# A change to a kernel

A Trainium2 kernel in raw Bass. Each change is traced through the code before it is run; then its result is given, and at the end why.

## The inputs

From the reference program:

~~~python
kernel_name = 'mk_cond_resid_d2_seqx_r4_969e3c'
~~~

The reference program's inputs, by name, type and shape:

~~~text
x: float32 [2, 1024, 256]
fside_Bx8_0: float32 [2, 8]
condB_sharedgateprob: float32 [2]
itok_B_0_2: int32 [2]
L0_cond_Wg: float32 [8, 256, 1024]
L0_cond_Wu: float32 [8, 256, 1024]
L0_cond_Wd: float32 [8, 1024, 256]
L0_cond_Sg: float32 [256, 1024]
L0_cond_Su: float32 [256, 1024]
L0_cond_Sd: float32 [1024, 256]
L1_cond_W1: float32 [256, 64]
L1_cond_b1: float32 [64]
L1_cond_v: float32 [64]
~~~

## The kernel

This version passes the check below. Parts that the changes do not touch are left out, as marked.

~~~python
import itertools
from contextlib import ExitStack
from math import prod
import concourse.bass as bass
from concourse import mybir
F32 = mybir.dt.float32
F32R = mybir.dt.float32r
I32 = mybir.dt.int32
ALU = mybir.AluOpType
ACT = mybir.ActivationFunctionType
AX_X = mybir.AxisListType.X
P = 128
# ... lines 13 to 16 left out
NP = 7
def cond_resid_kernel(nc, x, fside, shared_gate, prompt_type, Wg, Wu, Wd, Sg, Su, Sd, W1, b1, v, out):
    B, S, D = x.shape
    E, _, F = Wg.shape
    A = W1.shape[1]
    KD = D // P
    NT = S // BANK
# ... lines 24 to 26 left out
    PAIR = 2
    LAG = 2
    HB = LAG + 1
    WR = 3
    DR = 3
    DN = 8
    RAWS = 2
# ... lines 34 to 42 left out
    NU = len(uses)
# ... lines 44 to 50 left out
    round_at = {n - WR: n for n in range(WR, NU)}
    x_dram = x.rearrange("b (h j p) d -> b h p j d", p=P, j=PIECE)
    out_dram = out.rearrange("b (h j p) d -> b h p j d", p=P, j=PIECE)
    with ExitStack() as ctx:
# ... lines 55 to 86 left out
        w0_parts = place("w0_parts", [P, 2, NP - 2, P], F32R, l1_at[1])
# ... lines 88 to 95 left out
        raw = place("raw", [P, RAWS, 8, PAIR * P], F32, work_at)
# ... lines 97 to 134 left out
        zero = sb("zero", [P, 1])
        warm = sb("warm", [P, 1])
        ident = sb("ident", [P, P])
        before = sb("before", [P, P])
        after = sb("after", [P, P])
# ... lines 140 to 211 left out
        wq_kept = nc.dram_tensor("wq_kept", [NU, P, 2, NP, P], F32, kind="Internal").ap()
# ... lines 213 to 216 left out
        e_ps = bank("e_ps")
        v_both = banks("v_both", 2)
# ... lines 219 to 230 left out
        xT_done = sem("xT_done")
        xT_copied = sem("xT_copied")
        xT_own = sem("xT_own")
        s_done = [sem(f"s_done{b}") for b in range(B)]
        w0_stored = sem("w0_stored")
        xs_hi_done = [sem(f"xs_hi_done{b}") for b in range(B)]
        xs_split = [sem(f"xs_split{b}") for b in range(B)]
        staged_g = [sem(f"staged_g{s}") for s in range(RAWS)]
        staged_u = [sem(f"staged_u{s}") for s in range(RAWS)]
# ... lines 240 to 246 left out
        t_step = sem("t_step")
        gu0_hi_done = sem("gu0_hi_done")
        gu0_split = sem("gu0_split")
# ... lines 250 to 258 left out
        p_done = {q: sem(f"p{q}_done") for q in range(1, NP + 1)}
        seeded = sem("seeded")
# ... lines 261 to 351 left out
        X1 = [g_ps, v_ps[1], g_ps, e_ps]
        COL = e_ps[:, 0:NJ]
        ROW = [ps[:, 0:P] for ps in (g_ps, acc[0][NT - 1])]
        BLK = [ps[:, 0:NJ] for ps in (e_ps, v_ps[0])]
        MAXB = [[e_ps, e_ps], [acc[d][NT - 1] for d in range(KD)]]
# ... lines 357 to 370 left out
        LAST = [[g_ps[:], v_ps[0]], [acc[0][1], e_ps[:]]]
        ATT = [[e_ps[:]], [acc[1][1][:, 0:BANK // 2], acc[1][0][:, 0:BANK // 2]]]
# ... lines 373 to 382 left out
        def home(q, p):
            return c_hi[q][p % len(c_hi[q])][:], c_lo[q][p % len(c_lo[q])][:]
        CONST_STEPS = 6 + 6 + 12 + 4 + 6 + 6 + 2 + B * (6 + 6 + 3)
        SQ = {5: 0, 7: 1, 6: 2, 3: 3}
        X1_AT = 20
# ... lines 388 to 393 stand in the diff
            return s_tmp[SQ[q]][:]
        def x_source(b, q):
            if q in SQ:
                return sum_of(b, q)
            t, k = BLOCK[q]
# ... lines 399 to 402 left out
        def load_w(queue, m, w, tiles, rows, sem):
            e, f = uses[m * PAIR]
            n = len(tiles)
            s, at, cols = m % RAWS, tiles[0] * P, slice((f + tiles[0]) * P, (f + tiles[0] + n) * P)
            queue.dma_start(raw[:, s, rows, at:at + n * P],
                            w[e % E][:, cols].rearrange("(k p) f -> p k f", p=P)).then_inc(sem, 16)
        def load_gu(queue, m):
            g, u = (Wg, Wu) if uses[m * PAIR][0] < E else ([Sg], [Su])
            load_w(queue, m, g, range(PAIR), slice(1, 3), staged_g[m % RAWS])
            load_w(queue, m, u, range(PAIR), slice(0, 4, 3), staged_u[m % RAWS])
        MOVES = list(itertools.product(range(KD), range(P // CUT), range(P // CUT)))
        def move_x1(queue, b, n):
            k, a, c = MOVES[n]
            cols = slice(k * P + a * CUT, k * P + (a + 1) * CUT)
# ... lines 417 to 425 left out
        def load_x_cut(queue, k, a):
            rows = slice(a * CUT, (a + 1) * CUT)
# ... lines 428 to 430 left out
        def _(sp):
# ... lines 432 to 434 left out
            load_w(sp, 0, Wg, (1,), slice(1, 3), staged_g[0])
            load_w(sp, 0, Wu, (1,), slice(0, 4, 3), staged_u[0])
            for i in range(NJ // PIECE):
                sp.wait_ge(x_loaded[i], 16)
            load_gu(sp, 1)
            sp.dma_start(probs[:], fside.unsqueeze(0).broadcast_to([P, B, E])).then_inc(gates_loaded, 16)
            sp.dma_start(sg[:], shared_gate.unsqueeze(0).broadcast_to([P, B])).then_inc(gates_loaded, 16)
            load_d(sp, 0)
            load_d(sp, 1)
            sp.dma_start(ptype_i[:], prompt_type.unsqueeze(0).broadcast_to([P, B])).then_inc(l1_loaded, 16)
            sp.dma_start(W1_sb[:], W1.rearrange("(k p) a -> p k a", p=P)).then_inc(l1_loaded, 16)
            for t in range(NT):
                sp.dma_start(b1_sb[t * A:(t + 1) * A, :], b1.unsqueeze(1)).then_inc(l1_loaded, 16)
                sp.dma_start(v_sb[t * A:(t + 1) * A, t:t + 1], v.unsqueeze(1)).then_inc(l1_loaded, 16)
# ... lines 449 to 452 left out
                sp.dma_start(wd_kept[k], wd[:, k % DR].bitcast(F32)).then_inc(wd_stored[k % DR], 16)
            for n in range(NU):
                m = n // PAIR + RAWS
                if n == 0:
                    sp.wait_ge(gu0_split, 1)
# ... lines 458 to 470 stand in the diff
                        load_x_cut(sp, k, n - 4)
                if n % PAIR == 0 and n // PAIR >= KEEP:
                    keep_d(n // PAIR - KEEP)
            def fetch_d(p):
                k = SP0 + p
# ... lines 476 to 482 left out
            for n in range(NU):
# ... lines 484 to 489 left out
                if n == 0:
                    sp.wait_ge(w0_stored, 16)
                sp.dma_start(wq[:, i % WR].bitcast(F32), wq_kept[n]).then_inc(wq_fetched[i % WR], 16)
# ... lines 493 to 508 left out
        def _(pool):
# ... lines 510 to 515 left out
            def t_made(ins):
                t_steps[0] += 1
                ins.then_inc(t_step, 1)
                pool.wait_ge(t_step, t_steps[0])
            nc.gpsimd.memset(zero[:], 0.0).then_inc(ones_ready, 1)
# ... lines 521 to 524 left out
            def split(src, hi, lo, n, hi_done, hi_count, lo_done):
                nc.gpsimd.tensor_tensor(hi, src, zero[:, 0:1].unsqueeze(2).broadcast_to([P, n, P]),
                                        ALU.add).then_inc(hi_done, 1)
                pool.wait_ge(hi_done, hi_count)
                nc.gpsimd.tensor_tensor(lo, src, hi.bitcast(F32), ALU.subtract).then_inc(lo_done, 1)
            def combine(s, cols):
                w = raw[:, s, :, cols]
                n = cols.stop - cols.start
                t_made(nc.gpsimd.tensor_tensor(w[:, 4:6, :], w[:, 1:4:2, :],
                                               w[:, 0:1, :].broadcast_to([P, 2, n]), ALU.subtract))
                t_made(nc.gpsimd.tensor_tensor(w[:, 6, :], w[:, 3, :], w[:, 4, :], ALU.add))
                t_made(nc.gpsimd.tensor_tensor(w[:, 7, :], w[:, 2, :], w[:, 6, :], ALU.subtract))
            def split_d(n):
                if n == 0:
                    pool.wait_ge(staged_d[0], 16)
                own = slice(n * KD, (n + 1) * KD)
                hi, lo = wd[:, 0, 0, own, :], wd[:, 0, 1, own, :]
                nc.gpsimd.tensor_tensor(hi, raw_d[0][:, own, :], zero[:, 0:1].unsqueeze(2).broadcast_to([P, KD, P]),
                                        ALU.add).then_inc(d_hi_done, 1)
                pool.wait_ge(d_hi_done, n + 1)
                nc.gpsimd.tensor_tensor(lo, raw_d[0][:, own, :], hi.bitcast(F32), ALU.subtract).then_inc(d_split, 1)
            def rest_d(k):
                own = slice(0, PAIR * KD)
                pool.wait_ge(d_hi_done, PAIR + k)
                nc.gpsimd.tensor_tensor(wd[:, k % DR, 1, own, :], raw_d[k % RAWD][:, own, :],
                                        wd[:, k % DR, 0, own, :].bitcast(F32), ALU.subtract).then_inc(d_split, PAIR)
            td_steps = [0]
            def sums_d(k):
# ... lines 553 to 557 left out
                td_made(nc.gpsimd.tensor_tensor(w[:, 4:6, :], w[:, 1:4:2, :], w[:, 0:2, :], ALU.subtract))
                td_made(nc.gpsimd.tensor_tensor(w[:, 6, :], w[:, 3, :], w[:, 4, :], ALU.subtract))
                td_made(nc.gpsimd.tensor_tensor(w[:, 7, :], w[:, 2, :], w[:, 6, :], ALU.subtract))
            def rest_td(k):
                pool.wait_ge(td_hi_done, k + 1)
# ... lines 563 to 583 stand in the diff
                                                  pattern=[[sign, P]], channel_multiplier=-sign))
                const(nc.gpsimd.iota(lane_i[:], pattern=[[0, 1]], base=0, channel_multiplier=1))
                const(nc.gpsimd.iota(to_i[:], pattern=[[1, NJ]], base=0, channel_multiplier=0))
                const(nc.gpsimd.tensor_copy(lane[:], lane_i[:]))
                const(nc.gpsimd.tensor_copy(to[:], to_i[:]))
            def lanes():
                for at in LANES[1:]:
                    const(nc.gpsimd.tensor_scalar(lane[at:at + LANE, :], lane[at:at + LANE, :], -float(at), None, ALU.add))
# ... lines 592 to 594 left out
            def lane_parts():
                for k in range(3):
                    const(nc.gpsimd.tensor_tensor(lane[:], lane[:], lane_at[:, k:k + 1], ALU.subtract))
            def lane_signs():
                const(nc.gpsimd.tensor_scalar(first_lane[:], lane_at[:, 0:1], -1.0 / NJ, 1.0, ALU.mult, ALU.add))
                for low, sign, k in ((low_sum, sum_sign, 0), (low_carry, carry_sign, 1)):
                    const(nc.gpsimd.tensor_scalar(low[:], lane_at[:, k:k + 1], lane_at[:, k + 1:k + 2], 1.0 / NJ,
                                                  ALU.subtract, ALU.mult))
                    const(nc.gpsimd.tensor_scalar(sign[:], low[:], -2.0, 1.0, ALU.mult, ALU.add))
# ... lines 604 to 612 left out
            def flags():
# ... lines 614 to 617 left out
                const(nc.gpsimd.tensor_scalar(w_before[:], is_post[:], -1.0, 1.0, ALU.mult, ALU.add))
                const(nc.gpsimd.tensor_scalar(w_after[:], is_pre[:], -1.0, 1.0, ALU.mult, ALU.add))
                const(nc.gpsimd.tensor_tensor(w_self[:], is_pre[:], is_post[:], ALU.add))
            def biases():
                for flag, w in ((f_before, w_before), (f_after, w_after), (f_self, w_self)):
                    const(nc.gpsimd.tensor_scalar(flag[:], w[:], 1.0, -NEG_INF, ALU.subtract, ALU.mult))
                const(nc.gpsimd.tensor_tensor(cnt_slope[:], w_before[:], w_after[:], ALU.subtract))
                const(nc.gpsimd.tensor_scalar(cnt_rest[:], w_after[:], float(S - 1), None, ALU.mult))
                const(nc.gpsimd.tensor_tensor(cnt_rest[:], cnt_rest[:], w_self[:], ALU.add))
            def mask_of(b):
                one = slice(b, b + 1)
                const(nc.gpsimd.tensor_scalar(cnt[:, b, :], pos[:], cnt_slope[:, one], cnt_rest[:, one],
                                              ALU.mult, ALU.add))
                const(nc.gpsimd.tensor_scalar(mask[:, b, :], ident[:], w_self[:, one], None, ALU.mult))
                const(nc.gpsimd.tensor_scalar(mask_part[:], before[:], w_before[:, one], None, ALU.mult))
                const(nc.gpsimd.tensor_tensor(mask[:, b, :], mask[:, b, :], mask_part[:], ALU.add))
            def mask_after(b):
                const(nc.gpsimd.tensor_scalar(mask_part[:], after[:], w_after[:, b:b + 1], None, ALU.mult))
                const(nc.gpsimd.tensor_tensor(mask[:, b, :], mask[:, b, :], mask_part[:], ALU.add))
            def block_masks(b):
                one = slice(b, b + 1)
                for m, one_way, other_way in ((blk_mask, blk_before, blk_after), (blk_mask_to, blk_after, blk_before)):
                    const(nc.gpsimd.tensor_scalar(m[:, b, :], one_way[:], w_before[:, one], None, ALU.mult))
                    const(nc.gpsimd.tensor_scalar(blk_part[:], other_way[:], w_after[:, one], None, ALU.mult))
                    const(nc.gpsimd.tensor_tensor(m[:, b, :], m[:, b, :], blk_part[:], ALU.add))
            def mask_ends(b):
                for m in (mask[:, b, :], blk_mask[:, b, :], blk_mask_to[:, b, :]):
                    const(nc.gpsimd.tensor_scalar(m, m, 1.0, -NEG_INF, ALU.subtract, ALU.mult))
            def wide_mask():
                const(nc.gpsimd.tensor_copy(ident_r[:], ident[:]))
                const(nc.gpsimd.tensor_tensor(mask_wide[:], mask[:, 1, :].unsqueeze(1).broadcast_to([P, BANK // P, P]),
                                              zero[:, 0:1].unsqueeze(2).broadcast_to([P, BANK // P, P]), ALU.add))
            def make_gates():
                pool.wait_ge(gates_loaded, 2 * 16)
                nc.gpsimd.tensor_scalar(sg_rest[:], sg[:], -1.0, 1.0, ALU.mult, ALU.add).then_inc(gate_step, 1)
                nc.gpsimd.tensor_copy(gates[:, :, E:NEXP], sg[:].unsqueeze(2)).then_inc(gate_step, 1)
# ... lines 654 to 668 stand in the diff
                if n % PAIR == 0:
                    if k >= 1:
                        rest_d(k)
                    if k >= 1:
                        rest_td(k - 1)
# ... lines 674 to 680 left out
            def rest_carry(b, n):
                half = slice(n * BANK, (n + 1) * BANK)
                pool.wait_ge(carry_exp, b * NJ + (n + 1) * BANK // P)
                nc.gpsimd.tensor_tensor(carry_low[b][:], carry[b][:, half], low_carry[:, 0:1].broadcast_to([P, BANK]),
# ... lines 685 to 687 left out
                nc.gpsimd.tensor_tensor(carry_r[b][:, half], carry_low[b][:], carry_r[b][:, half].bitcast(F32),
                                        ALU.add).then_inc(carry_done, 1)
            def sums_h(p):
# ... lines 691 to 696 left out
                nc.gpsimd.tensor_tensor(s3[:], a_own[:], a21[p % 2][:], ALU.subtract).then_inc(sum_made["s3"], 1)
                pool.wait_ge(sum_made["s3"], p + 1)
                pool.wait_ge(h_done[1], i + 2)
                nc.gpsimd.tensor_tensor(a21[p % 2][:], a21[p % 2][:], a_own[:], ALU.add).then_inc(sum_made["s1"], 1)
                pool.wait_ge(c_split["s3"], p + 1)
                nc.gpsimd.tensor_tensor(s3[:], a_own[:], s3[:], ALU.subtract).then_inc(sum_made["s2"], 1)
# ... lines 703 to 705 left out
                nc.gpsimd.tensor_tensor(a12[:], a12[:], s3[:], ALU.subtract).then_inc(sum_made["s4"], 1)
            def join():
                joins = [0]
                def joined_to(d, t, src):
                    dst = xT[:, 1, d, t * BANK:(t + 1) * BANK]
                    joins[0] += 1
                    nc.gpsimd.tensor_tensor(dst, dst, src, ALU.add).then_inc(joined, 1)
# ... lines 713 to 720 left out
            def split_x1(n, part):
                two = slice(n * JB, (n + 1) * JB)
                if part == 0:
                    nc.gpsimd.tensor_tensor(x1_hi[:, two, :], x1[0][:, two, :],
                                            zero[:, 0:1].unsqueeze(2).broadcast_to([P, JB, XA]),
                                            ALU.add).then_inc(x1_rounded, 1)
                else:
                    pool.wait_ge(x1_rounded, n + 1 - NB // 2)
                    nc.gpsimd.tensor_tensor(x1_lo[:, two, :], x1[0][:, two, :], x1_hi[:, two, :].bitcast(F32),
                                            ALU.subtract).then_inc(x1_split, 1)
# ... lines 731 to 780 left out
            rows = slice(0, 2 * LANE)
            nc.gpsimd.tensor_tensor(pick[:], blk_pick[rows, :].unsqueeze(2).broadcast_to([2 * LANE, NJ, P]),
                                    zero[rows, 0:1].unsqueeze(2).broadcast_to([2 * LANE, NJ, P]),
                                    ALU.add).then_inc(pick_made, 1)
            half = slice(NJ // 2, NJ)
            pool.wait_ge(prob_hi_done, 1)
            pool.wait_ge(dve_l1, DVE_L1["ediag", 1])
            nc.gpsimd.tensor_tensor(prob_lo[:, half, :], probT[0][:, half, :], prob_hi[:, half, :].bitcast(F32),
                                    ALU.subtract).then_inc(prob_split, 1)
# ... lines 790 to 795 left out
            two = slice(blocks.start, blocks.stop)
            nc.gpsimd.tensor_tensor(x2[:, b, two, :], x2[:, b, two, :], x1[b][:, two, 0:D], ALU.add).then_inc(x1_added, 1)
        @block.scalar
        def _(act):
            load_x(act, 1)
            load_w(act, 0, Wg, (0,), slice(1, 3), first_g)
            load_w(act, 0, Wu, (0,), slice(0, 4, 3), first_u)
            act.wait_ge(ones_ready, 2)
            nc.scalar.activation(warm[:], zero[:], ACT.Silu).then_inc(warm_done, 1)
            def copy_xT(b, *blocks):
                for t, k in blocks:
                    act.wait_ge(xT_done, (b * NT + t) * KD + k + 1)
                    nc.scalar.activation(xT[:, b, k, t * BANK:(t + 1) * BANK], acc[k][t][:],
                                         ACT.Copy).then_inc(xT_copied, 1)
            def round_x(b, q):
                if (b, q) == (1, ROUNDED[1][0]):
                    act.wait_ge(w0_stored, 16)
                if q in SQ:
                    act.wait_ge(s_done[b], SQ[q] + 1)
                elif b == 0:
                    act.wait_ge(xT_done, BLOCK[q][0] * KD + BLOCK[q][1] + 1)
                else:
# ... lines 818 to 824 stand in the diff
                    act.wait_ge(p_done[3], n - WR + 1)
                    act.wait_ge(wq_stored[n % WR], n // WR * 16)
                s, j = n // PAIR % RAWS, n % PAIR
                part = slice(2 if n == 1 else 0, NP)
                nc.scalar.activation(weights(n)[0][:, part, :], raw[:, s, 1 + part.start:8, j * P:(j + 1) * P],
                                     ACT.Copy).then_inc(gu_hi_done, 1)
            def round_d(k):
# ... lines 832 to 835 left out
                own = slice(0, PAIR * KD)
# ... lines 837 to 840 left out
                                     ACT.Copy).then_inc(td_hi_done, 1)
            def seed(i):
                act.wait_ge(p_done[1], i + 1)
                if i >= NU + 2:
                    act.wait_ge(h_done[0], i - 1)
# ... lines 846 to 852 stand in the diff
                if i >= 2:
                    act.wait_ge(h_done[0], i - 1)
                nc.scalar.activation(silu0[:, i % 2, :], g_ps[:], ACT.Silu).then_inc(silu0_done, 1)
            def keep_p7(i):
                act.wait_ge(p_done[7], i + 1)
                if i > 1:
                    act.wait_ge(up1_done, i - 1)
                nc.scalar.activation(p7_sb[:], e_ps[:], ACT.Copy).then_inc(p7_copied, 1)
            def keep_v(i):
                act.wait_ge(p_done[6], i + 1)
                if i > 1:
                    act.wait_ge(gate1_done, i - 1)
                nc.scalar.activation(v_part[:], v_ps[i % 2][:], ACT.Copy).then_inc(v_copied, 1)
            def gate_second(i):
                if i == 0:
                    act.wait_ge(p_done[4], 1)
                else:
                    act.wait_ge(gate1_done, i)
                    act.wait_ge(h_done[1], i)
                nc.scalar.activation(silu1[:], gate1[:] if i else e_ps[:], ACT.Silu).then_inc(silu1_done, 1)
            def round_h(t, i):
                act.wait_ge(h_done[t], i + 1)
                if i >= HB:
                    act.wait_ge(down_done[t], i - HB + 1)
                nc.scalar.activation(h_hi[t][:, i % HB, :], h_of(t, i), ACT.Copy).then_inc(h_hi_done[t], 1)
# ... lines 878 to 912 left out
            def copy_col(b):
                act.wait_ge(col_done, b + 1)
                nc.scalar.activation(score_col[:, b, :].rearrange("p (n j) -> p n j", j=NJ),
                                     COL.unsqueeze(1).broadcast_to([P, P // NJ, NJ]), ACT.Copy).then_inc(col_ready, 1)
# ... lines 917 to 949 left out
            def round_carry(b, n):
                half = slice(n * BANK, (n + 1) * BANK)
# ... lines 952 to 955 left out
            def exp_probs(b, blocks):
                act.wait_ge(col_ready, b + 1)
                for j in blocks:
                    n, at = j * P // BANK, slice(j * P % BANK, j * P % BANK + P)
# ... lines 960 to 977 left out
            round_x(0, 1)
            round_x(0, 2)
            act.wait_ge(xT_done, KD + 1)
            nc.scalar.activation(X21[0], acc[0][1][:], ACT.Copy).then_inc(xs_hi_done[0], 1)
            act.wait_ge(xs_split[0], 1)
            copy_xT(0, BLOCK[1])
            round_x(0, 4)
            act.wait_ge(staged_g[0], 16)
            nc.scalar.activation(weights(1)[0][:, 0:2, :], raw[:, 0, 1:3, P:PAIR * P], ACT.Copy).then_inc(gu1_hi_done, 1)
            act.wait_ge(xs_split[0], 2)
            copy_xT(0, BLOCK[2])
            gate_first(0)
            round_x(0, 5)
            act.wait_ge(xs_split[0], ROUNDED[0].index(4) + 1)
# ... lines 992 to 1030 stand in the diff
                    round_c("s1", p - 1)
                    round_c("s2", p - 1)
                seed(i + 1)
                gate_second(i)
                first_bank(L1_STEP.get(i))
                if p:
                    round_c("s4", p - 1)
                gate_first(i + 1)
                if p == SPS:
                    round_c("s3", p)
                keep_p7(i + 1)
                round_c("a11", p)
                keep_v(i + 1)
                second_bank(L1_STEP.get(i))
            def odd(i, p):
                if p < SPS:
                    round_c("s3", p)
                if i + 1 < NG:
                    seed(i + 1)
# ... lines 1050 to 1052 left out
                gate_second(i)
                if i + 1 < NG:
                    gate_first(i + 1)
                round_c("a22", p)
                if i + 1 < NG:
                    keep_p7(i + 1)
                round_c("a12", p)
                if i + 1 < NG:
                    keep_v(i + 1)
# ... lines 1062 to 1095 left out
        def _(dve):
# ... lines 1097 to 1099 left out
            def combine_x(b, q):
                a11, a12, a21, a22 = (half_of(b, t, k) for t in range(NT) for k in range(KD))
                if b:
                    dve.wait_ge(xs_split[0], len(ROUNDED[0]))
                    dve.wait_ge(x_turned, KD * NT)
                dst = sum_of(b, q)
                if q == 5:
                    ins = nc.vector.scalar_tensor_tensor(out=dst, in0=a22 if b else acc[1][1][:], scalar=-1.0, in1=a21,
                                                         op0=ALU.mult, op1=ALU.subtract)
                elif q == 7:
                    ins = nc.vector.tensor_tensor(dst, a11, a21 if b else acc[0][1][:], ALU.subtract)
                elif q == 6:
                    dve.wait_ge(s_done[b], SQ[5] + 1)
                    ins = nc.vector.scalar_tensor_tensor(out=dst, in0=sum_of(b, 5), scalar=-1.0, in1=a11,
                                                         op0=ALU.mult, op1=ALU.subtract)
                else:
                    dve.wait_ge(s_done[b], SQ[6] + 1)
                    ins = nc.vector.tensor_tensor(dst, a12, sum_of(b, 6), ALU.subtract)
                ins.then_inc(s_done[b], 1)
            def turn_x(k, t):
                half = slice(t * BANK, (t + 1) * BANK)
                dve.wait_ge(x_cut_loaded[k], P // CUT * 16)
                nc.vector.transpose(xT[:, 1, k, half], x_cut[:, k, half]).then_inc(x_turned, 1)
            def rest_x(b, q):
                dve.wait_ge(xs_hi_done[b], ROUNDED[b].index(q) + 1)
                nc.vector.tensor_tensor(xs_lo[b][:, XQ[q], :], x_source(b, q),
                                        xs_hi[b][:, XQ[q], :].bitcast(F32), ALU.subtract).then_inc(xs_split[b], 1)
            def rest_w(n):
                dve.wait_ge(gu_hi_done, n)
                hi, lo = weights(n)
                s, j = n // PAIR % RAWS, n % PAIR
                part = slice(2 if n == 1 else 0, NP)
                nc.vector.tensor_tensor(lo[:, part, :], raw[:, s, 1 + part.start:8, j * P:(j + 1) * P],
                                        hi[:, part, :].bitcast(F32), ALU.subtract).then_inc(gu_split, 1)
            rest_x(0, 1)
            rest_x(0, 2)
            dve.wait_ge(xs_hi_done[0], ROUNDED[0].index(0) + 1)
            nc.vector.tensor_copy(half_of(0, 1, 0), acc[0][1][:]).then_inc(xT_own, 1)
            nc.vector.tensor_tensor(X21[1], acc[0][1][:], X21[0].bitcast(F32), ALU.subtract).then_inc(xs_split[0], 1)
            dve.wait_ge(xs_hi_done[0], ROUNDED[0].index(4) + 1)
            dve.wait_ge(xT_own, 1)
            combine_x(0, 5)
            rest_x(0, 4)
            dve.wait_ge(gu1_hi_done, 1)
            nc.vector.tensor_tensor(weights(1)[1][:, 0:2, :], raw[:, 0, 1:3, P:PAIR * P],
                                    weights(1)[0][:, 0:2, :].bitcast(F32), ALU.subtract).then_inc(gu1_split, 1)
            dve.wait_ge(xT_copied, COPIED.index(1) + 1)
            dve.wait_ge(xs_split[0], ROUNDED[0].index(0) + 1)
            combine_x(0, 7)
            rest_x(0, 5)
# ... lines 1150 to 1158 stand in the diff
            REST_X1 = {X1_AT + 9 + 2 * k: (q,) for k, q in enumerate(ROUNDED[1])}
            def gate_of(i):
                b, n = groups[i][:2]
                e = uses[n][0]
                return gates[:, b, e:e + 1]
            def second_gate(i):
                dve.wait_ge(p_done[4], i + 1)
                dve.wait_ge(v_copied, i)
                if i:
                    dve.wait_ge(silu1_done, i)
                nc.vector.tensor_tensor(gate1[:], e_ps[:], v_part[:], ALU.add).then_inc(gate1_done, 1)
            def second_up(i):
                dve.wait_ge(p_done[5], i + 1)
                dve.wait_ge(p7_copied, i)
                if 1 <= i <= PAIR:
                    dve.wait_ge(h_done[1], i)
                nc.vector.tensor_tensor(up1[:], v_ps[i % 2][:], p7_sb[:], ALU.add).then_inc(up1_done, 1)
            def hidden_second(i):
                dve.wait_ge(silu1_done, i + 1)
                if i:
                    dve.wait_ge(up1_done, i)
                else:
                    dve.wait_ge(p_done[3], 1)
                if i >= NU:
                    r, p = i - NU, (i - NU) // PAIR
                    if i == NU:
                        dve.wait_ge(gu_split, NU - 1)
                        dve.wait_ge(gu0_split, 3)
                        dve.wait_ge(d_split, NU)
                        dve.wait_ge(td_split, NU // PAIR)
                    if r % PAIR == 0:
                        dst = a21[p % 2]
                        if p >= 2:
                            dve.wait_ge(c_split["s1"], p - 1)
                    else:
                        dst = a_own
                        dve.wait_ge(c_split["a11"], p + 1)
                        if p < SPS:
                            dve.wait_ge(sum_made["s3"], p + 1)
                else:
                    dst = h1
                    if i:
                        dve.wait_ge(h_split[1], i)
                    else:
                        dve.wait_ge(gate_step, 3)
                nc.vector.scalar_tensor_tensor(out=dst[:], in0=silu1[:], scalar=gate_of(i), in1=up1[:] if i else UP0_BANK[:],
                                               op0=ALU.mult, op1=ALU.mult).then_inc(h_done[1], 1)
            def hidden_first(i):
                if i == 0:
                    dve.wait_ge(gate_step, 3)
                dve.wait_ge(silu0_done, i + 1)
                dve.wait_ge(p_done[3] if i else p_done[6], i + 1)
                if i < NU:
                    dst = v_ps[i % 2][:]
                else:
                    r, p = i - NU, (i - NU) // PAIR
                    if r % PAIR == 0:
                        dst = a_own[:]
                        if p:
                            dve.wait_ge(c_split["a22"], p)
                            dve.wait_ge(sum_made["s2"], p)
                    else:
                        dst = a12[:]
                        if p:
                            dve.wait_ge(c_split["s4"], p)
                nc.vector.scalar_tensor_tensor(out=dst, in0=silu0[:, i % 2, :], scalar=gate_of(i),
                                               in1=v_ps[i % 2][:], op0=ALU.mult, op1=ALU.mult).then_inc(h_done[0], 1)
            def rest_c(q, p):
# ... lines 1227 to 1230 left out
                nc.vector.tensor_tensor(lo, src[:], hi.bitcast(F32), ALU.subtract).then_inc(c_split[q], 1)
            def empty(i):
# ... lines 1233 to 1239 left out
                nc.vector.tensor_tensor(dst, TURN, dst, ALU.add).then_inc(emptied, 1)
            def rest_h(t, i):
                dve.wait_ge(h_hi_done[t], i + 1)
                nc.vector.tensor_tensor(h_lo[t][:, i % HB, :], h_of(t, i), h_hi[t][:, i % HB, :].bitcast(F32),
                                        ALU.subtract).then_inc(h_split[t], 1)
            def add_acc(t):
                half = slice(t * BANK, (t + 1) * BANK)
                dve.wait_ge(down_done[t], NU)
                for d in range(KD):
                    nc.vector.tensor_tensor(xT[:, 0, d, half], acc[d][t][:], xT[:, 0, d, half],
                                            ALU.add).then_inc(acc_read[t], 1)
            def last_adds():
                dve.wait_ge(res_step, 4)
                dve.wait_ge(emptied, LAST_TURN - FIRST_TURN + 1)
                for t, d, at, n in ((0, 0, 0, BANK), (0, 1, 0, BANK), (1, 0, 0, BANK),
# ... lines 1255 to 1259 left out
                    nc.vector.tensor_tensor(some, LAST[t][d][:, at:at + n], some, ALU.add).then_inc(acc_read[t], 1)
# ... lines 1261 to 1276 left out
                step_done("before", b, nc.vector.tensor_tensor_scan(
                    row_before[b][:, 1:P], row[b][:, 0:P - 1], row[b][:, 0:P - 1], NEG_INF, ALU.max, ALU.max))
                step_done("after", b, nc.vector.tensor_tensor_scan(
                    row_after[b][:, P - 2::-1], row[b][:, P - 1:0:-1], row[b][:, P - 1:0:-1], NEG_INF,
                    ALU.max, ALU.max))
# ... lines 1282 to 1344 left out
            def rest_sum(b):
                dve.wait_ge(sum_rounded, b + 1)
                nc.vector.scalar_tensor_tensor(out=blk_sum[:, b, :], in0=SUM[b], scalar=low_sum[:, 0:1],
                                               in1=blk_sum[:, b, :].bitcast(F32), op0=ALU.mult,
                                               op1=ALU.add).then_inc(sum_copied, 1)
            def finish(b, *parts):
                for k in parts:
                    blocks = PARTS[b][k]
                    j, n = blocks.start, b * NJ + blocks.start
                    some, at = slice(j, blocks.stop), slice(j % HEAD, j % HEAD + len(blocks))
# ... lines 1355 to 1360 left out
                    if (b, k) == SCALED:
                        continue
                    after_step(f"rden{j}", b)
                    for i in blocks:
                        nc.vector.scalar_tensor_tensor(out=x2[:, b, i, :], in0=pair[:, i % HEAD, 0:D],
                                                       scalar=rden[:, b, i:i + 1], in1=x1[b][:, i, 0:D],
                                                       op0=ALU.mult, op1=ALU.add).then_inc(out_done, 1)
# ... lines 1368 to 1379 left out
                elif k in (5, 6):
                    spread_out(0, k - 5)
            def second_layer_bank(k):
                if k == 3:
                    carried_maxima(0)
# ... lines 1385 to 1406 stand in the diff
                hidden_first(i)
                rest_h(1, i)
                rest_h(0, i)
                if i in TURN_X1:
                    turn_x(*TURN_X1[i])
                for q in COMBINE_X1.get(i, ()):
                    combine_x(1, q)
                for q in REST_X1.get(i, ()):
                    rest_x(1, q)
            def even(i, p):
                second_gate(i)
# ... lines 1418 to 1420 left out
                second_up(i)
                hidden_second(i)
                second_layer_bank(L1_STEP.get(i))
                if p == 0:
                    c12, c22 = into("s4", 1), into("s1", 1)
                    nc.vector.tensor_tensor(c12, c12, c22, ALU.subtract).then_inc(x_less, 1)
# ... lines 1427 to 1429 left out
                hidden_first(i)
# ... lines 1431 to 1436 left out
            def odd(i, p):
                second_gate(i)
                empty(i - 1)
                second_up(i)
                hidden_second(i)
# ... lines 1442 to 1444 left out
                hidden_first(i)
# ... lines 1446 to 1449 left out
            def last_odd(i, p):
# ... lines 1451 to 1456 left out
                nc.vector.tensor_tensor(res[:], P_BANK["s2"], res[:], ALU.add).then_inc(res_step, 1)
# ... lines 1458 to 1460 left out
                nc.vector.tensor_tensor(p7_sb[:], P_BANK["s3"], res[:], ALU.add).then_inc(res_step, 1)
# ... lines 1462 to 1465 left out
                nc.vector.tensor_tensor(c11, P_BANK["a11"], c11, ALU.add).then_inc(res_step, 1)
                block_weights(0)
                dve.wait_ge(res_step, 2)
                nc.vector.tensor_tensor(c21, c21, p7_sb[:], ALU.add).then_inc(res_step, 1)
# ... lines 1470 to 1493 left out
        def _(pe):
            def transpose_x(t):
                n = NJ // NT
                for k in range(KD):
# ... lines 1498 to 1502 left out
                    mm.then_inc(xT_done, 1)
            def keep_busy(n, *banks):
                for k in range(n):
                    nc.tensor.matmul(banks[k % len(banks)][:], blank[:, 0:P], blank[:], start=True, stop=True)
# ... lines 1507 to 1510 left out
            def product(q, i, ps, start):
                b = groups[i][0]
                if i == first_of_b[b]:
                    pe.wait_ge(xs_split[b], XQ[q] + 1)
                elif i == 1:
                    pe.wait_ge(xs_split[0], ROUNDED[0].index(q) + 1)
# ... lines 1517 to 1519 left out
            def first_group(first_half):
# ... lines 1521 to 1528 left out
                for ps, w, t, signals in steps:
                    for k in range(KD):
                        if ps is g_ps:
                            pe.wait_ge(gu0_split, 1)
                            pe.wait_ge(xs_split[0], k + 1)
                        elif ps is v_ps[0]:
                            pe.wait_ge(gu0_split, 2)
                        elif ps is e_ps and k == 0:
                            pe.wait_ge(xs_split[0], ROUNDED[0].index(0) + 1)
                        elif ps is e_ps:
                            pe.wait_ge(xs_split[0], ROUNDED[0].index(4) + 1)
                        else:
                            pe.wait_ge(xT_copied, COPIED.index(4) + 1)
# ... lines 1542 to 1576 left out
            def p3(i):
                pe.wait_ge(up1_done, i)
                product(3, i, v_ps[i % 2], False)
            def down(t, i):
                b, n, first, end = groups[i]
                pe.wait_ge(d_split, n + 1)
                if first and b == 0:
                    pe.wait_ge(xs_split[0], len(ROUNDED[0]))
                    pe.wait_ge(xT_own, 1)
                    pe.wait_ge(xT_copied, len(BLOCK))
# ... lines 1587 to 1703 left out
            def bank_free(n):
# ... lines 1705 to 1710 left out
                elif n >= len(POOLED):
                    if n - len(POOLED) in BY_ACT:
                        pe.wait_ge(scaled, BY_ACT.index(n - len(POOLED)) + 1)
# ... lines 1714 to 1766 left out
                    pe.wait_ge(silu0_done, L1_AT + L1_EVERY * k + 2)
                    score_rows(0)
            pe.wait_ge(blank_ready, 1)
            keep_busy(7, *v_ps)
            pe.wait_ge(ident_ready, 1)
# ... lines 1772 to 1778 stand in the diff
            gate_end(1)
            p7(1)
            p6(1)
            for i in range(1, NG):
                if i == L1_AT:
# ... lines 1784 to 1792 left out
                        own_sum("a11", p)
                        own_sum("s3", p)
                    else:
                        own_sum("s2", p)
                elif i >= LAG:
# ... lines 1798 to 1807 stand in the diff
                if i >= NU + LAG:
                    turn_sum(i)
                elif i >= LAG:
                    down(1, i - LAG)
            last_down(0, 1)
# ... lines 1813 to 1856 left out
~~~

## The check

Each version is built for the chip and then run in the instruction-level simulator with its race detector on. The run must end, and the outputs must be finite and agree with the reference within bounds. A version can fail by a data race, a semaphore race, a deadlock, NaN or inf, wrong values, a read of memory that it has not written, or a refusal by the build. The simulator fills memory that was never written with NaN and refuses most reads of bytes that still belong to an earlier tile. The race detector takes semaphore waits and drains, with what follows from them, as order. Queue order serves between TensorE's matmuls and transposes, except in the row-tile case below; on another engine it does not order a compute instruction's write after an earlier compute instruction's read, whatever the distance. It also counts as data races, when nothing orders them, two engines on one PSUM bank and 32-partition quadrant, reads included; two matmuls from different row tiles of one tiling mode into one bank and quadrant; and two Pool instructions in which different Q7 cores both read or both write the same 16 partitions, the cores being counted from each operand's start partition. A wait on an engine's compute instruction covers its earlier compute instructions. Most reads of SBUF or PSUM bytes last written under another tensor's name are refused, padding included.

## Change 1, to the kernel above

~~~diff
--- before.py
+++ after.py
@@ -388,6 +388,10 @@
         BLOCK = {1: (0, 0), 2: (0, 1), 4: (1, 1)}
         ROUNDED = ((1, 2, 0, 4, 5, 7, 6, 3), (1, 2, 7, 6, 4, 5, 3))
         COPIED = (1, 2, 4)
+        def sums_made(n):
+            singles = range(PAIR, 3 * PAIR)
+            before = n // PAIR if n not in singles else 1 + n - PAIR
+            return 3 * (before + 1 + (len(singles) // PAIR if n >= singles.stop else 0))
         def sum_of(b, q):
             if b == 0:
                 return {7: acc[0][1], 5: v_ps[1], 6: acc[0][0], 3: acc[1][0]}[q][:]
@@ -458,13 +462,13 @@
                     sp.dma_start(wq_kept[0][:, :, 0:2, :], wq[:, 0, :, 0:2, :].bitcast(F32)).then_inc(wq_stored[0], 16)
                     continue
                 sp.wait_ge(gu_split, n)
-                if n == 1:
-                    sp.wait_ge(gu0_split, 3)
-                    sp.dma_start(wq_kept[0][:, :, 2:NP, :], w0_parts[:].bitcast(F32)).then_inc(w0_stored, 16)
-                if n % PAIR == PAIR - 1 and m < NU // PAIR:
+                if n % PAIR == PAIR - 1 and PAIR < m < NU // PAIR:
                     load_gu(sp, m)
                 sp.dma_start(wq_kept[n], wq[:, n % WR].bitcast(F32)).then_inc(wq_stored[n % WR], 16)
-                if n == 1:
+                if n == 2:
+                    sp.wait_ge(gu0_split, 3)
+                    load_gu(sp, PAIR)
+                    sp.dma_start(wq_kept[0][:, :, 2:NP, :], w0_parts[:].bitcast(F32)).then_inc(w0_stored, 16)
                     load_d(sp, 2)
                 if 4 <= n < 4 + P // CUT:
                     for k in range(KD):
@@ -563,21 +567,30 @@
                 nc.gpsimd.tensor_tensor(wd[:, k % DR, 1, 4:DN, :], raw_d[k % RAWD][:, 4:DN, :],
                                         wd[:, k % DR, 0, 4:DN, :].bitcast(F32), ALU.subtract).then_inc(td_split, 1)
             def combine_pair(m):
-                s = m % RAWS
-                if m:
-                    pool.wait_ge(staged_g[s], (m // RAWS + 1) * 16)
-                    pool.wait_ge(staged_u[s], (m // RAWS + 1) * 16)
-                    combine(s, slice(0, PAIR * P))
-                    return
+                pool.wait_ge(staged_g[m % RAWS], (m // RAWS + 1) * 16)
+                pool.wait_ge(staged_u[m % RAWS], (m // RAWS + 1) * 16)
+                combine(m % RAWS, slice(0, PAIR * P))
+            def combine_one(n):
+                m, j = n // PAIR, n % PAIR
+                pool.wait_ge(staged_g[m % RAWS], (m // RAWS + 1) * 16)
+                pool.wait_ge(staged_u[m % RAWS], (m // RAWS + 1) * 16)
+                combine(m % RAWS, slice(j * P, (j + 1) * P))
+            def split_first():
                 hi, lo = weights(0)
-                w = raw[:, s, :, 0:P]
+                w = raw[:, 0, :, 0:P]
                 pool.wait_ge(first_g, 16)
                 split(w[:, 1:3, :], hi[:, 0:2, :], lo[:, 0:2, :], 2, gu0_hi_done, 1, gu0_split)
                 pool.wait_ge(first_u, 16)
                 split(w[:, 0:4:3, :], UP0[0], UP0[1], 2, gu0_hi_done, 2, gu0_split)
-                pool.wait_ge(staged_g[s], 16)
-                pool.wait_ge(staged_u[s], 16)
-                combine(s, slice(0, PAIR * P))
+            def parts_hi():
+                pool.wait_ge(xT_done, KD * NT)
+                nc.gpsimd.tensor_tensor(w0_parts[:, 0], raw[:, 0, 3:8, 0:P],
+                                        zero[:, 0:1].unsqueeze(2).broadcast_to([P, NP - 2, P]),
+                                        ALU.add).then_inc(gu0_hi_done, 1)
+            def parts_lo():
+                pool.wait_ge(gu0_hi_done, 3)
+                nc.gpsimd.tensor_tensor(w0_parts[:, 1], raw[:, 0, 3:8, 0:P], w0_parts[:, 0].bitcast(F32),
+                                        ALU.subtract).then_inc(gu0_split, 1)
             def edges():
                 for m, sign in ((before, 1), (after, -1)):
                     const(nc.gpsimd.affine_select(out=m[:], in_=ones[:], compare_op=ALU.is_gt, fill=0.0, base=0,
@@ -654,15 +667,19 @@
                 pool.wait_ge(gate_step, 2)
                 nc.gpsimd.tensor_tensor(gates[:, :, 0:E], probs[:], sg_rest[:].unsqueeze(2).broadcast_to([P, B, E]),
                                         ALU.mult).then_inc(gate_step, 1)
+            split_first()
             combine_pair(0)
+            combine_one(2)
+            make_gates()
+            parts_hi()
+            combine_one(3)
+            parts_lo()
             for n in range(NU):
-                if n % PAIR == 0 and n + PAIR < NU:
+                if n == PAIR:
+                    combine_one(4)
+                    combine_one(5)
+                elif n % PAIR == 0 and n and n + PAIR < NU:
                     combine_pair(n // PAIR + 1)
-                if n == 0:
-                    make_gates()
-                if n == 0:
-                    pool.wait_ge(xT_done, KD * NT)
-                    split(raw[:, 0, 3:8, 0:P], w0_parts[:, 0], w0_parts[:, 1], NP - 2, gu0_hi_done, 3, gu0_split)
                 if n < PAIR:
                     split_d(n)
                 k = n // PAIR - 1
@@ -818,7 +835,7 @@
                     act.wait_ge(x_turned, BLOCK[q][1] * NT + BLOCK[q][0] + 1)
                 nc.scalar.activation(xs_hi[b][:, XQ[q], :], x_source(b, q), ACT.Copy).then_inc(xs_hi_done[b], 1)
             def round_w(n):
-                act.wait_ge(t_step, 3 * (n // PAIR + 1))
+                act.wait_ge(t_step, sums_made(n))
                 if n == 2:
                     act.wait_ge(p_done[3], 1)
                 if n >= WR:
@@ -846,7 +863,7 @@
                 elif i >= 2:
                     act.wait_ge(h_split[0], i - 1)
                 elif i == 1:
-                    act.wait_ge(xs_split[0], ROUNDED[0].index(5) + 1)
+                    act.wait_ge(s_done[0], SQ[6] + 1)
                 nc.scalar.activation(v_ps[i % 2][:], g_ps[:], ACT.Copy).then_inc(seeded, 1)
             def gate_first(i):
                 act.wait_ge(p_done[2], i + 1)
@@ -992,39 +1009,46 @@
             copy_xT(0, BLOCK[4])
             round_x(0, 7)
             round_w(1)
+            seed(1)
             round_x(0, 6)
+            gate_second(0)
+            round_w(2)
+            keep_p7(1)
+            gate_first(1)
+            round_h(0, 0)
+            keep_v(1)
+            round_x(0, 3)
+            seed(2)
+            round_w(3)
+            gate_second(1)
+            keep_p7(2)
+            gate_first(2)
+            round_h(1, 0)
+            keep_v(2)
+            round_h(0, 1)
+            seed(3)
+            round_h(1, 1)
             ROUND_X1 = {X1_AT + 8 + 2 * k: (q,) for k, q in enumerate(ROUNDED[1])}
-            for i in range(NU):
-                seed(i + 1)
-                if i == 0:
-                    round_w(2)
-                elif i == 1:
-                    round_w(3)
+            for i in range(PAIR, NU):
+                if i > PAIR:
+                    seed(i + 1)
                 gate_second(i)
-                if i == 0:
-                    round_x(0, 3)
-                elif i == PAIR:
+                if i == PAIR:
                     round_w(4)
                 gate_first(i + 1)
-                if i < PAIR:
-                    keep_p7(i + 1)
-                    round_h(0, i)
-                    keep_v(i + 1)
-                    round_h(1, i)
-                else:
-                    round_h(1, i)
-                    keep_p7(i + 1)
-                    round_h(0, i)
-                    keep_v(i + 1)
-                if i in round_at and i > 1:
+                round_h(1, i)
+                keep_p7(i + 1)
+                round_h(0, i)
+                keep_v(i + 1)
+                if i in round_at:
                     round_w(round_at[i])
                 for q in ROUND_X1.get(i, ()):
                     round_x(1, q)
                 if i == PAIR:
                     round_td(0)
-                if i % PAIR and i > 1:
+                if i % PAIR:
                     round_td(i // PAIR)
-                elif i and i % PAIR == 0:
+                else:
                     round_d(i // PAIR)
             def even(i, p):
                 if p:
@@ -1150,9 +1174,6 @@
             combine_x(0, 6)
             rest_x(0, 7)
             rest_w(1)
-            dve.wait_ge(xs_hi_done[0], ROUNDED[0].index(6) + 1)
-            dve.wait_ge(xT_copied, COPIED.index(2) + 1)
-            combine_x(0, 3)
             rest_x(0, 6)
             COMBINE_X1 = {X1_AT + 2 * k: (q,) for k, q in enumerate(SQ)}
             TURN_X1 = {X1_AT - 8 + 2 * k * NT + 2 * t: (k, t) for k in range(KD) for t in range(NT)}
@@ -1385,22 +1406,28 @@
                     block_args(0)
                 elif k in (6, 7):
                     prob_args(0, k - 6)
-            for i in range(NU):
-                if i == 0:
-                    rest_w(2)
-                    rest_x(0, 3)
+            hidden_first(0)
+            rest_w(2)
+            dve.wait_ge(xT_copied, COPIED.index(2) + 1)
+            combine_x(0, 3)
+            rest_h(0, 0)
+            second_gate(1)
+            hidden_second(0)
+            second_up(1)
+            rest_x(0, 3)
+            rest_w(3)
+            hidden_first(1)
+            rest_h(1, 0)
+            rest_h(0, 1)
+            hidden_second(1)
+            second_up(2)
+            second_gate(2)
+            for i in range(PAIR, NU):
+                if i == PAIR:
+                    rest_h(1, 1)
                 else:
                     second_gate(i)
                     second_up(i)
-                if 1 <= i <= PAIR:
-                    rest_h(1, i - 1)
-                    if i == 1:
-                        rest_w(3)
-                if i < PAIR:
-                    hidden_first(i)
-                    hidden_second(i)
-                    rest_h(0, i)
-                    continue
                 hidden_second(i)
                 if i - 1 in round_at:
                     rest_w(round_at[i - 1])
@@ -1772,7 +1799,6 @@
             transpose_x(0)
             keep_busy(2, *v_ps)
             transpose_x(1)
-            keep_busy(2, e_ps)
             first_group(True)
             gate_start(1)
             first_group(False)
@@ -1798,10 +1824,13 @@
                     down(0, i - LAG)
                 if i + 1 < NG:
                     gate_end(i + 1)
-                p3(i)
+                if i > 1:
+                    p3(i)
                 if i + 1 < NG:
                     p7(i + 1)
                     p6(i + 1)
+                if i == 1:
+                    p3(i)
                 second_bank(L1_STEP.get(i))
                 if i == NG - 1:
                     last_down(0, 0)
~~~

### Trace

1. Hunks, in order.
- `sums_made(n)`: new count on `t_step`.
- SP: `load_gu(2)`, the `w0_parts` store and `load_d(2)` move from n=1 to n=2.
- Pool helpers: `combine_one`, `split_first`, `parts_hi`, `parts_lo` on `raw`, `w0_parts`, `gu0_hi_done`, `gu0_split`.
- Pool order: pairs 1 and 2 are combined one use at a time.
- `round_w` waits on `sums_made(n)`.
- `seed(1)` waits `s_done[0]` >= 3 instead of `xs_split[0]` >= 5.
- ACT: groups 0 and 1 are unrolled, with `seed(1)` before `round_x(0, 6)`.
- DVE: `combine_x(0, 3)` moves and loses a wait; groups 0 and 1 are unrolled.
- PE: `keep_busy(2, e_ps)` goes; `p3(1)` moves behind `p7(2)` and `p6(2)`.

2. `t_step`: `singles` is 2..5. `sums_made` gives 3 for n=1, then 6, 9, 12, 15 for n=2..5. For n=6: before=3, so 3*(3+1+2)=18; n=8 gives 21. Pool does pair 0 (3), ones 2, 3, 4, 5 (6, 9, 12, 15), pair 3 at loop n=4 (18), pair 4 at n=6 (21). At the tail `n + PAIR < NU` stops after the last pair, as before. The counts match.

3. Raw slot 0. Is `load_gu(2)` too early? SP at n=2 has passed `gu_split` >= 2 and `gu0_split` >= 3. The first covers `rest_w(1)`, behind ACT's `round_w(1)`, and the separate 0:2 part of weights(1). The second covers `parts_lo`, the last Pool reader. `combine_one(4)` and `(5)` wait for 32 on slot 0's staging semaphores, so their writes of rows 4 to 7 also follow those reads. At n=1, m=2 fails `PAIR < m`, so there is no double load. At n=3, m=3 loads slot 1 after `gu_split` >= 3, behind uses 2 and 3. At n=5, m=4 reloads slot 0 after `gu_split` >= 5. No staging semaphore receives a new round before the waits on its old round.

4. Pool ordering. Rows 4 to 7 of pair 0 are complete through `t_made` before `parts_hi` reads rows 3:8. `parts_hi` keeps `xT_done` >= KD*NT and makes `gu0_hi_done` 3; `parts_lo` waits for 3 and makes `gu0_split` 3. `combine_one(3)` writes columns 128:256 of slot 1 while ACT may read 0:128: disjoint. The `w0_parts` store follows `gu0_split` 3, and `round_x(1, 1)` still waits for `w0_stored`.

5. `seed(1)` writes `v_ps[1]`, which holds sum 5. Who may still read it? The readers are `round_x(0, 5)` on ACT, then `rest_x(0, 5)` and `combine_x(0, 6)` on DVE. `s_done[0]` counts 5, 7, 6, 3 as 1, 2, 3, 4. Value 3 is `combine_x(0, 6)`, issued after `rest_x(0, 5)`, which itself waited for ACT's rounding. All three are closed by `act.wait_ge(s_done[0], SQ[6] + 1)`.

6. `combine_x(0, 3)` reads `acc[0][0]`, also read by ACT's `round_x(0, 6)`. Does dropping the `xs_hi_done` wait give a bank collision, which the Trainium skill's PSUM page says counts even for read against read? `rest_x(0, 6)` now precedes it, and waits for `xs_hi_done[0]` >= 7, the same value. Its destination `acc[1][0]` keeps the `xT_copied` wait. Closed.

7. Circular waits, first groups.
- DVE `hidden_first(0)` needs `gate_step` 3, `silu0_done` 1 and `p_done[6]` 1. `make_gates` stands behind only pair 0 and use 2; the printed `first_group` waits need earlier splits only.
- ACT: `seed(1)`, `round_x(0, 6)`, `gate_second(0)`, `round_w(2)`, `keep_p7(1)`, `gate_first(1)`, `round_h(0, 0)`, `keep_v(1)`. `p6(1)` needs `xs_split` 7, given by `rest_x(0, 6)` before `hidden_first(0)`.
- `round_x(0, 3)` needs `s_done` 4, given before `second_gate(1)`. `seed(2)` needs `h_split[0]` 1, from `rest_h(0, 0)`, also before `second_gate(1)`.
- PE can do `p7(2)` and `p6(2)` before `p3(1)`: no printed producer they need waits for `p3(1)`. `p3(1)` needs `up1_done` 1 and `xs_split` 8, which DVE issues before `hidden_first(1)`.
- DVE `rest_h(0, 1)` needs ACT past `keep_v(2)`, hence `p6(2)`, already ahead of `p3(1)`. `seed(3)` needs `h_split[0]` 2, then `round_h(1, 1)` feeds `rest_h(1, 1)`. No cycle in the printed waits.

8. Temporaries. `silu1`: `gate_second(1)` waits `h_done[1]` >= 1, and `hidden_second(0)` needs only silu1 and group 0's products. `gate1`: `second_gate(2)` waits `silu1_done` >= 2. `up1`: `second_up(2)` waits `h_done[1]` >= 2, so `hidden_second(1)` has read it; for i=3, `rest_h(1, 2)` waits through `round_h(1, 2)` on `h_done[1]` >= 3. `h1`: `hidden_second(1)` waits `h_split[1]` >= 1, supplied by `rest_h(1, 0)`; `hidden_second(2)` waits for 2, supplied by `rest_h(1, 1)`. `p7_sb` and `v_part` keep their `up1_done` and `gate1_done` guards. `silu0[:, 0]` in `gate_first(2)` waits `h_done[0]` >= 1.

9. `v_ps` banks: `p6(2)` writes `v_ps[0]`, while `second_up(1)` and `p3(1)` use `v_ps[1]`. `seed(2)` follows `rest_h(0, 0)` and `seed(3)` follows `rest_h(0, 1)`. Slot 1 of `wq` is overwritten by `round_w(4)` only after `p_done[3]` >= 2, so the later `p3(1)` is safe. `hidden_first(1)` waits `p_done[3]` >= 2.

10. `e_ps`: `p7(2)` used to follow `p3(1)`, whose `up1_done` >= 1 also covered `second_gate(1)`. Now it precedes. Likewise `second_up(2)` stands before `second_gate(2)`, so `up1_done` 2 no longer covers that read before `p7(3)`. Does `p7` wait for `gate1_done` itself? The body of `p7` is left out, so this cannot be closed from the printed lines; no fault is shown either.

11. `acc` banks: `down(0, 0)` first runs at i=2 and waits for all eight `xs_split[0]`, so `combine_x(0, 3)` and its rounding are finished. `UP0_BANK` is read by `hidden_second(0)` before `rest_h(1, 0)`. Removing `keep_busy(2, e_ps)` takes away scratch matmuls with `start=True` and no signal. The remaining calls still set the `v_ps` bits that seeded accumulation needs, by the PSUM page of the Trainium skill.

12. SP order: the `w0_parts` store depends on Pool only through `parts_lo`, which needs the slot 1 loads issued earlier. `load_d(2)` merely comes later, and Pool's uses 4 and 5 need only `load_gu(2)`, ahead of it. `round_at` gives 5 at i=2; `round_w(4)` is explicit and `rest_w(4)` comes at DVE i=2. Each use is rounded once.

13. Weighing: counts, slot reuse and queue orders close. The riskiest new access is the early `seed(1)` write of `v_ps[1]`, closed by the `s_done[0]` wait. The remaining exposure is a data race on `e_ps` should the unseen `p7` have leaned on `p3`'s wait. The forecast is a pass.

Verdict before the run: it passes the check (chance of passing: 73 in 100).

### Result

The version passed the check. It also gave the right result on a Trainium2 chip.

## Why change 1 passed

A near version failed with a data race:

~~~text
PsumBankConflict: PSUM bank conflict (core 0): Activation WRITE(v_both) and the earlier DVE READ(v_both) both use PSUM bank 7, partitions 0-31, and nothing orders them: the earlier instruction is DVE instruction #11 and engine Activation is only synchronized with DVE instructions through #10.
[cut]
~~~

From that version to this one:

~~~diff
--- before.py
+++ after.py
@@ -864,5 +864,5 @@
                     act.wait_ge(h_split[0], i - 1)
                 elif i == 1:
-                    act.wait_ge(xs_split[0], ROUNDED[0].index(5) + 1)
+                    act.wait_ge(s_done[0], SQ[6] + 1)
                 nc.scalar.activation(v_ps[i % 2][:], g_ps[:], ACT.Copy).then_inc(seeded, 1)
             def gate_first(i):
~~~

The most fragile place is `seed(1)`, an ACT write of `v_ps[1]`. That bank holds sum 5 for `round_x(0, 5)`, `rest_x(0, 5)` and finally `combine_x(0, 6)`, which reads `sum_of(b, 5)`.

In the kernel before the change, `seed(1)` came after `round_x(0, 6)` on ACT, and `act.wait_ge(s_done[b], SQ[q] + 1)` there waits for `s_done[0]` >= 3, the completion of `combine_x(0, 6)`. The old `xs_split[0]` >= 5 was enough only because of that. The change issues `seed(1)` first, so its own wait must cover the read, and `act.wait_ge(s_done[0], SQ[6] + 1)` does: value 3.

The near version differs only in this line. The fifth `xs_split[0]` increment is `rest_x(0, 5)`, and the next DVE instruction is `combine_x(0, 6)`. This fits the message: ACT synchronized through #10, the unordered read being #11, bank 7. The message does not name the calls, so the mapping is likely, though the adjacent ids fit it.

The deciding rule is the task's own: an engine wait covers only instructions up to the one that gave the increment. The Trainium skill's PSUM page adds that two engines on one bank and quadrant at once collide.

The trace in hindsight. The forecast was right. Step 5 decided it, by counting `s_done[0]` to 3 at `combine_x(0, 6)`.

Step 8 is false in "needs only silu1 and group 0's products": `hidden_second(0)` also waits `gate_step` >= 3, already met by `hidden_first(0)`.

Step 7 is false in "`make_gates` stands behind only pair 0 and use 2": `split_first()` with its `first_g` and `first_u` waits also precedes it. It is also false in that the `first_group` waits "need earlier splits only": one of them is on `xT_copied`, which ACT's copies raise. Neither adds a cycle, as the run ended.

Step 12 is false in "depends on Pool only through `parts_lo`": the store also follows `sp.wait_ge(gu_split, 2)`, and use 2's rounding needs `t_step` >= 6 from `combine_one(2)`.

Step 10 rested on the left-out body of `p7`; the passing run settles that the checker finds no `e_ps` race, without showing the line. Step 7's freedom from cycles also rested partly on left-out PE code, and the run ended.

To carry over. When a bank's overwrite is moved ahead of another instruction on its engine, check whether that instruction's wait was what ordered the bank's last reader, and count the new wait's value up to that reader.
